# A change to a kernel

A Trainium2 kernel in Tile for eight cores. Each change is traced through the code before it is run; then its result is given, and at the end why.

## The inputs

From the reference program:

~~~python
kernel_name = 'mk_xattn_ffn_d1_seqx_r4_f4103c'
~~~

The reference program's inputs, by name, type and shape, before any split over the cores:

~~~text
x: bfloat16 [4, 512, 512]
ctx_512: bfloat16 [4, 512, 128]
L0_xattn_W_k: bfloat16 [128, 128]
L0_xattn_b_k: bfloat16 [128]
L0_xattn_ln_gamma: bfloat16 [512]
L0_xattn_ln_beta: bfloat16 [512]
L0_ffn_Wg: bfloat16 [8, 512]
L0_ffn_W1: bfloat16 [8, 352, 512]
L0_ffn_W2: bfloat16 [8, 352, 512]
L0_ffn_W3: bfloat16 [8, 512, 352]
~~~

## The kernel

This version passes the check below.

~~~python
from contextlib import ExitStack
import concourse.bass as bass
from concourse import mybir
from concourse.libnrt import (
    TRN2_NUM_CORES_PER_NODE,
    CoreAddress,
    get_dma_mask_from_physical,
    logical_to_physical_core_id,
)
from concourse.masks import make_identity
BF = mybir.dt.bfloat16
F32 = mybir.dt.float32
ALU = mybir.AluOpType
ACTF = mybir.ActivationFunctionType
AX = mybir.AxisListType
C = 48
NJ = C // 16
HS = [(0, 128), (128, 128), (256, 96)]
PARTS = [[(0, 512)], [(0, 256), (256, 512)]]
GROUP = [list(range(8))]
def input_shard_spec():
    return {
        "x": (("core_a", "core_b"), "hbm", None),
        "ctx_512": (("core_a", "core_b"), None, None),
    }
def kernel(tc, ins, outs):
    nc = tc.nc
    x, ctx = ins["x"], ins["ctx_512"]
    wk, gam, bet = ins["L0_xattn_W_k"], ins["L0_xattn_ln_gamma"], ins["L0_xattn_ln_beta"]
    wg, w1, w2, w3 = (ins["L0_ffn_" + n] for n in ("Wg", "W1", "W2", "W3"))
    out = outs[0]
    with tc.sbuf_pool(name="sb", bufs=1) as sb, ExitStack() as stack, tc.sbuf_pool(name="wk", bufs=2) as wp, \
            tc.psum_pool(name="ps", bufs=2) as ps:
        ctxn = sb.tile([128, 4, 128], BF, name="ctxn")
        nc.sync.dma_start(out=ctxn[:], in_=ctx[0].rearrange("(p c) d -> p c d", c=4))
        xin = sb.tile([128, 2, 512], BF, name="xin")
        xv = x[0].rearrange("(t p) d -> p t d", p=128)
        nc.scalar.dma_start(out=xin[:, 0], in_=xv[:, 0])
        wkn = sb.tile([128, 128], BF, name="wkn")
        nc.sync.dma_start(out=wkn[:], in_=wk[:, :])
        nc.scalar.preload_act_table_set("natural_log_exp_and_others")
        nc.sync.dma_start(out=xin[:, 1], in_=xv[:, 1])
        gb = sb.tile([128, 2, 512], BF, name="gb")
        nc.sync.dma_start(out=gb[:, 0], in_=gam[:].partition_broadcast(128))
        nc.sync.dma_start(out=gb[:, 1], in_=bet[:].partition_broadcast(128))
        wgn = sb.tile([8, 512], BF, name="wgn")
        nc.sync.dma_start(out=wgn[:], in_=wg[:, :])
        wr = [sb.tile([128, 3, 512], BF, name=f"wr{i}") for i in range(2)]
        w3r = sb.tile([128, 4, 352], BF, name="w3r")
        def load_expert(e, wr, w3r):
            one = bass.ds(e, 1)
            for i, w in enumerate((w1, w2)):
                nc.sync.dma_start(out=wr[i][:, 0:2], in_=w[one, 0:256].rearrange("e (i p) d -> p (e i) d", p=128))
                nc.sync.dma_start(out=wr[i][:96, 2], in_=w[one, 256:352].rearrange("e p d -> (e p) d"))
            nc.sync.dma_start(out=w3r[:], in_=w3[one].rearrange("e (k p) h -> p (e k) h", p=128))
        load_expert(nc.sync.partition_id(), wr, w3r)
        idb = sb.tile([128, 128], BF, name="idb")
        make_identity(nc, idb[:])
        mean = sb.tile([128, 128], BF, name="mean")
        nc.vector.memset(mean[:], 1.0 / 512)
        flag = sb.tile([1, 9], mybir.dt.int32, name="flag")
        wsrc = sb.tile([128, 512], BF, name="wsrc")
        nc.vector.memset(wsrc[:], 0.0)
        mhalf = sb.tile([128, 1], F32, name="mhalf")
        nc.gpsimd.memset(mhalf[:], -0.5)
        tri = sb.tile([128, 128], BF, name="tri")
        nc.gpsimd.memset(tri[:], 1.0)
        nc.gpsimd.affine_select(out=tri[:], in_=tri[:], compare_op=ALU.is_gt, fill=0.0, base=0,
                                pattern=[[1, 128]], channel_multiplier=-1)
        iota = sb.tile([128, C], BF, name="iota")
        nc.gpsimd.iota(iota[:], pattern=[[1, C]], base=1, channel_multiplier=0,
                       allow_small_or_imprecise_dtypes=True)
        def pst(shape, dt, tag):
            return ps.tile(shape, dt, tag=tag, name=tag)
        def copy(eng, dst, src):
            if eng is nc.scalar:
                eng.copy(dst, src)
            else:
                eng.tensor_copy(dst, src)
        cc = sb.tile([128, 4, 128], BF, name="cc")
        am = sb.tile([128, 128], BF, name="am")
        cT = sb.tile([128, 4, 128], BF, name="cT")
        bT = sb.tile([128, 4, 128], BF, name="bT")
        bTg = sb.tile([128, 4, 128], BF, name="bTg")
        wgh = sb.tile([128, 2, 4, 8], BF, name="wgh")
        xTs = [sb.tile([128, 4, 128], BF, name=f"xT{t}") for t in range(2)]
        def cp(row):
            return row.rearrange("q (p c) -> q c p", c=4)
        def warm(n, cols=256):
            w_ps = pst([128, 512], F32, "y")
            for _ in range(n):
                nc.tensor.matmul(w_ps[:, :cols], lhsT=mean[:], rhs=wsrc[:, :cols], start=True, stop=True)
        def x_t(t):
            xt_ps = pst([128, 4, 128], BF, "tp")
            for c in range(4):
                nc.tensor.transpose(xt_ps[:, c], xin[:, t, c::4], idb[:])
            nc.scalar.copy(xTs[t][:], xt_ps[:])
        def keys():
            cT_ps = pst([128, 4, 128], BF, "tp")
            for c in range(4):
                nc.tensor.transpose(cT_ps[:, c], ctxn[:, c], idb[:])
            mc_ps = pst([128, 1], F32, "y")
            for c in range(4):
                nc.tensor.matmul(mc_ps[:], lhsT=ctxn[:, c], rhs=mean[:, 0:1], start=(c == 0), stop=(c == 3))
            m_ps = pst([128, 128], F32, "y")
            for c in range(4):
                nc.tensor.matmul(m_ps[:], lhsT=mean[:], rhs=ctxn[:, c], start=(c == 0), stop=(c == 3))
            mc = sb.tile([128, 1], F32, name="mc")
            nc.vector.tensor_copy(mc[:], mc_ps[:])
            nc.vector.tensor_scalar(cT[:], cT_ps[:], mc[:], None, ALU.subtract)
            nc.vector.tensor_tensor(cc[:], ctxn[:], m_ps[:].unsqueeze(1).broadcast_to([128, 4, 128]), ALU.subtract)
            T0.bn()
            a_ps = pst([128, 128], F32, "y")
            nc.tensor.matmul(a_ps[:], lhsT=wkn[:], rhs=wkn[:], start=True, stop=True)
            nc.scalar.copy(am[:], a_ps[:])
            x_t(0)
            b_ps = pst([128, 512], F32, "b")
            nc.tensor.matmul(b_ps[:], lhsT=am[:], rhs=cT[:].rearrange("d c p -> d (c p)"), start=True, stop=True)
            router_t()
            bv = b_ps[:].rearrange("d (c p) -> d c p", c=4)
            nc.scalar.copy(bT[:], bv)
            nc.vector.tensor_mul(bTg[:], bv, cp(gb[:, 0]))
        wgr = sb.tile([128, 4, 8], BF, name="wgr")
        def router_t():
            wg_ps = pst([128, 4, 8], BF, "tp")
            for c in range(4):
                nc.tensor.transpose(wg_ps[:, c], wgn[:, c::4], idb[:8, :8])
            nc.vector.tensor_copy(wgr[:], wg_ps[:])
        def router_w():
            wm_ps = pst([128, 8], F32, "y")
            for c in range(4):
                nc.tensor.matmul(wm_ps[:], lhsT=mean[:], rhs=wgr[:, c], start=(c == 0), stop=(c == 3))
            wgc = sb.tile([128, 4, 8], F32, name="wgc")
            nc.vector.tensor_tensor(wgc[:], wgr[:], wm_ps[:].unsqueeze(1).broadcast_to([128, 4, 8]), ALU.subtract)
            nc.vector.tensor_copy(wgh[:, 0], wgc[:])
            nc.vector.tensor_tensor(wgh[:, 1], wgc[:], wgh[:, 0], ALU.subtract)
        xr = [sb.tile([128, 8, 4, C], BF, name=f"xr{t}") for t in range(2)]
        yr = [[sb.tile([128, NJ, d1 - d0], BF, name=f"yr{t}{i}") for i, (d0, d1) in enumerate(PARTS[t])]
              for t in range(2)]
        oall = [[sb.tile([128, 8, d1 - d0], BF, name=f"oall{t}{i}") for i, (d0, d1) in enumerate(PARTS[t])]
                for t in range(2)]
        for o in oall[0] + oall[1]:
            nc.gpsimd.memset(o[:].bitcast(F32), 0.0)
        cl = stack.enter_context(tc.collective(
            replica_groups=GROUP, sems=10, shared_outs=[b[:] for b in (*xr, *yr[0], *yr[1], *oall[0], *oall[1])]))
        eps2 = sb.tile([128, 1], F32, name="eps2")
        nc.vector.memset(eps2[:], 1e-5)
        def rsqrt(out, var, eps, eng):
            if eng is nc.scalar:
                nc.scalar.activation(out[:], var[:], ACTF.Ln, bias=eps)
                nc.scalar.activation(out[:], out[:], ACTF.Exp, scale=-0.5)
                return
            nc.gpsimd.tensor_scalar(out[:], var[:], eps, None, ALU.add)
            nc.gpsimd.tensor_tensor(out[:], out[:], mhalf[:], ALU.pow)
        class Tok:
            def __init__(self, t):
                self.t = t
                self.xT, self.xi = xTs[t], xin[:, t]
            def new(self, name, shape, dt=F32):
                setattr(self, name, sb.tile(shape, dt, name=f"{name}_{self.t}"))
                return getattr(self, name)
            def bn(self):
                st, mv = self.new("st", [128, 6]), self.new("mv", [128, 2])
                nc.vector.bn_stats(st[:], self.xi)
                nc.vector.bn_aggr(mv[:], st[:])
                nc.vector.tensor_scalar(self.new("eb", [128, 1])[:], mv[:, 1:2], 512e-6, 512e-6 * 1e-5,
                                        ALU.mult, ALU.add)
                nc.vector.tensor_scalar(self.new("nm2", [128, 1])[:], mv[:, 0:1], -1.0, -1.0 / 512,
                                        ALU.mult, ALU.add)
            def u(self):
                u_ps = pst([128, 128], F32, "y")
                for c in range(4):
                    nc.tensor.matmul(u_ps[:], lhsT=cc[:, c], rhs=self.xT[:, c], start=(c == 0), stop=(c == 3))
                nc.scalar.copy(self.new("us", [128, 128], BF)[:], u_ps[:])
            def s(self):
                self.s_ps, self.g_ps = pst([128, 512], F32, "a"), pst([128, 512], F32, "b")
                for dst, m in ((self.s_ps, bT), (self.g_ps, bTg)):
                    nc.tensor.matmul(dst[:], lhsT=self.us[:], rhs=m[:].rearrange("d c p -> d (c p)"),
                                     start=True, stop=True)
            def sx(self):
                sx_ps = pst([128, 8], F32, "y")
                for i in range(2):
                    for c in range(4):
                        nc.tensor.matmul(sx_ps[:], lhsT=self.xT[:, c], rhs=wgh[:, i, c],
                                         start=(i + c == 0), stop=(i + c == 4))
                nc.vector.tensor_copy(self.new("sxs", [128, 8])[:], sx_ps[:])
            def sq(self):
                junk, ssq = self.new("junk", [128, 512], BF), self.new("ssq", [128, 1])
                nc.scalar.activation(junk[:], self.s_ps[:], ACTF.Square, scale=512 ** -0.5, accum_out=ssq[:])
                rsqrt(self.new("rs", [128, 1]), ssq, self.eb[:], nc.scalar)
            def center(self):
                nc.gpsimd.tensor_scalar(self.new("xc", [128, 512])[:], self.xi, self.nm2[:], None, ALU.add)
            def z(self):
                nc.vector.scalar_tensor_tensor(self.new("zs", [128, 4, 128])[:],
                                               self.g_ps[:].rearrange("t (c p) -> t c p", c=4), self.rs[:],
                                               cp(gb[:, 1]), ALU.mult, ALU.add)
            def mx(self):
                nc.vector.tensor_reduce(self.new("nmx", [128, 1])[:], self.zs[:].rearrange("t c p -> t (c p)"),
                                        AX.X, ALU.max, negate=True)
            def ex(self):
                nc.scalar.activation(self.new("es", [128, 4, 128], BF)[:], self.zs[:], ACTF.Exp, bias=self.nmx[:],
                                     accum_out=self.new("den", [128, 1])[:])
            def et(self):
                self.et_ps = pst([128, 4, 128], BF, "tp")
                for c in range(4):
                    nc.tensor.transpose(self.et_ps[:, c], self.es[:, c], idb[:])
            def x1(self):
                ri = self.new("ri", [128, 1])
                nc.vector.reciprocal(ri[:], self.den[:])
                x1 = self.new("xs1", [128, 512])
                nc.vector.scalar_tensor_tensor(cp(x1[:]), self.es[:], ri[:], cp(self.xc[:]), ALU.mult, ALU.add)
            def se(self, eng):
                eT = self.new("eT", [128, 4, 128], BF)
                copy(eng, eT[:], self.et_ps[:])
                self.se_ps = pst([128, 8], F32, "y")
                for c in range(4):
                    nc.tensor.matmul(self.se_ps[:], lhsT=eT[:, c], rhs=wgh[:, 0, c], start=(c == 0), stop=(c == 3))
            def sq2(self, eng):
                ssq = self.new("ssq2", [128, 1])
                nc.scalar.activation(self.junk[:], self.xs1[:], ACTF.Square, scale=512 ** -0.5, accum_out=ssq[:])
                rsqrt(self.new("r2", [128, 1]), ssq, eps2[:], eng)
            def xn(self):
                xn = self.new("xns", [128, 512], BF)
                for k in (slice(0, 256), slice(256, 512)):
                    nc.scalar.mul(xn[:, k], self.xs1[:, k], self.r2[:])
            def sc(self):
                sc, m8, sel = self.new("scs", [128, 8]), self.new("m8", [128, 8]), self.new("sel", [128, 8], BF)
                nc.vector.scalar_tensor_tensor(sc[:], self.se_ps[:], self.ri[:], self.sxs[:], ALU.mult, ALU.add)
                nc.vector.max(m8[:], sc[:])
                nc.vector.tensor_scalar(sel[:], sc[:], m8[:, 1:2], None, ALU.is_ge)
                self.rk_ps = pst([128, 8], F32, "y")
                nc.tensor.matmul(self.rk_ps[:], lhsT=tri[:], rhs=sel[:], start=True, stop=True)
            def scm(self):
                nc.vector.tensor_scalar(self.new("scd", [128, 8])[:], self.scs[:], self.m8[:, 0:1], None, ALU.subtract)
            def p(self, eng):
                rp = self.new("rp", [128, 8])
                nc.vector.scalar_tensor_tensor(rp[:], self.rk_ps[:], 1.0, self.sel[:], ALU.add, ALU.mult)
                eng.tensor_tensor(self.new("P", [128, 8, C], BF)[:],
                                  iota[:].unsqueeze(1).broadcast_to([128, 8, C]),
                                  rp[:].unsqueeze(2).broadcast_to([128, 8, C]), ALU.is_equal)
            def ee(self):
                nc.scalar.activation(self.new("ees", [128, 8])[:], self.scd[:], ACTF.Exp, scale=self.r2[:])
            def d(self, ks, tags, engs):
                xs = self.xs if ks[0] else self.new("xs", [128, 8, 4, C], BF)
                for k, tag, eng in zip(ks, tags, engs):
                    d_ps = pst([128, 8, C], F32, tag)
                    nc.tensor.matmul(d_ps[:], lhsT=self.xns[:, k * 128:(k + 1) * 128], rhs=self.P[:],
                                     start=True, stop=True)
                    copy(eng, xs[:, :, k], d_ps[:])
                if ks[-1] < 3:
                    return
                recv, dst = cl.sems[self.t], xr[self.t]
                n = cl.remote_dma_broadcast_einops(dst[:], xs[:], remote_sem=recv, rearrange="R p S k c -> S p R k c")
                cl.wait_inc(recv, n, acquire=[dst[:]])
            def gate(self):
                wu, wsm, w = self.new("wu", [128, 8]), self.new("wsm", [128, 1]), self.new("w", [128, 8])
                nc.vector.scalar_tensor_tensor(wu[:], self.ees[:], 1.0, self.sel[:], ALU.mult, ALU.mult,
                                               accum_out=wsm[:])
                nc.vector.reciprocal(wsm[:], wsm[:])
                nc.vector.tensor_scalar(w[:], wu[:], wsm[:], 0.5, ALU.mult, ALU.mult)
            def pwm(self, eng):
                eng.tensor_tensor(self.new("pw", [128, NJ, 8, 16], BF)[:],
                                  self.P[:].rearrange("p e (j c) -> p j e c", j=NJ),
                                  self.w[:].unsqueeze(1).unsqueeze(3).broadcast_to([128, NJ, 8, 16]), ALU.mult)
            def gate_t(self, eng):
                pt_ps = pst([128, NJ, 128], BF, "tp")
                for j in range(NJ):
                    nc.tensor.transpose(pt_ps[:, j], self.pw[:, j].rearrange("p e c -> p (e c)"), idb[:])
                copy(eng, self.new("pwT", [128, NJ, 128], BF)[:], pt_ps[:])
        wT = [sb.tile([128, 4, 352], BF, name=f"wT{i}") for i in range(2)]
        w3T = sb.tile([128, 3, 512], BF, name="w3T")
        def w12(i, m, eng, wr=wr, wT=wT):
            h0, hs = HS[i]
            t_ps = pst([128, 4, 128], BF, "tp")
            for k in range(4):
                nc.tensor.transpose(t_ps[:, k, :hs], wr[m][:hs, i, k * 128:(k + 1) * 128], idb[:hs, :hs])
            copy(eng, wT[m][:, :, h0:h0 + hs], t_ps[:, :, :hs])
        def w3t(i, eng, w3r=w3r, w3T=w3T):
            h0, hs = HS[i]
            t_ps = pst([128, 4, 128], BF, "tp")
            for k in range(4):
                nc.tensor.transpose(t_ps[:hs, k], w3r[:, k, h0:h0 + hs], idb[:])
            copy(eng, w3T[:hs, i], t_ps[:hs].rearrange("p a b -> p (a b)"))
        def glu1(a, tmp):
            nc.scalar.activation(tmp[:, 0], a, ACTF.Tanh, scale=0.5)
            nc.vector.scalar_tensor_tensor(tmp[:, 1], tmp[:, 0], 1.0, a, ALU.add, ALU.mult)
        def glu2(out, b, tmp):
            nc.vector.tensor_mul(out, tmp[:, 1], b)
        def count():
            c_ps = pst([1, 16], F32, "y")
            for t in range(2):
                nc.tensor.matmul(c_ps[:, t * 8:(t + 1) * 8], lhsT=mean[:, 0:1], rhs=T[t].sel[:], start=True, stop=True)
            over = sb.tile([1, 16], F32, name="over")
            nc.vector.tensor_scalar(over[:], c_ps[:], C / 512, None, ALU.is_gt)
            nc.vector.tensor_tensor(flag[:, 1:9], over[:, 0:8], over[:, 8:16], ALU.max)
            nc.vector.tensor_reduce(flag[:, 0:1], over[:], AX.X, ALU.max)
        def overflow():
            with tc.If(any_over > 0):
                xT2 = sb.tile([128, 4, 2, 128], BF, name="xT2")
                wo = [sb.tile([128, 8], F32, name=f"wo{t}") for t in range(2)]
                for t in range(2):
                    nc.vector.scalar_tensor_tensor(wo[t][:], T[t].rp[:], C + 0.5, T[t].w[:], ALU.is_gt, ALU.mult)
                    x_ps = pst([128, 4, 128], BF, "tp")
                    for k in range(4):
                        nc.tensor.transpose(x_ps[:, k], T[t].xns[:, k * 128:(k + 1) * 128], idb[:])
                    nc.vector.tensor_copy(xT2[:, :, t], x_ps[:])
                wr2 = [sb.tile([128, 3, 512], BF, name=f"wr2{i}") for i in range(2)]
                w3r2 = sb.tile([128, 4, 352], BF, name="w3r2")
                wT2 = [sb.tile([128, 4, 352], BF, name=f"wT2{i}") for i in range(2)]
                w3T2 = sb.tile([128, 3, 512], BF, name="w3T2")
                hT2 = sb.tile([128, 3, 256], BF, name="hT2")
                sg2 = sb.tile([128, 2, 256], F32, name="sg2")
                with tc.For_i(0, 8, 1) as e:
                    with tc.If(nc.values_load(flag[0:1, bass.ds(e + 1, 1)], min_val=0, max_val=1) > 0):
                        load_expert(e, wr2, w3r2)
                        for i in range(3):
                            w12(i, 0, nc.scalar, wr2, wT2)
                            w12(i, 1, nc.vector, wr2, wT2)
                            w3t(i, nc.vector, w3r2, w3T2)
                        for i, (h0, hs) in enumerate(HS):
                            ab = pst([128, 512], F32, "a"), pst([128, 512], F32, "b")
                            for dst, m in zip(ab, wT2):
                                for k in range(4):
                                    nc.tensor.matmul(dst[:hs, :256], lhsT=m[:, k, h0:h0 + hs],
                                                     rhs=xT2[:, k].rearrange("p t c -> p (t c)"),
                                                     start=(k == 0), stop=(k == 3))
                            glu1(ab[0][:hs, :256], sg2[:hs])
                            glu2(hT2[:hs, i], ab[1][:hs, :256], sg2[:hs])
                        for t in range(2):
                            y_ps = pst([128, 512], F32, "y")
                            for i, (h0, hs) in enumerate(HS):
                                nc.tensor.matmul(y_ps[:], lhsT=hT2[:hs, i, t * 128:(t + 1) * 128], rhs=w3T2[:hs, i],
                                                 start=(i == 0), stop=(i == 2))
                            nc.vector.scalar_tensor_tensor(T[t].xs1[:], y_ps[:], wo[t][:, bass.ds(e, 1)], T[t].xs1[:],
                                                           ALU.mult, ALU.add)
        class Ffn:
            def __init__(self, t):
                self.t = t
                self.xv = xr[t][:].rearrange("p r k (j c) -> p k j r c", j=NJ)
                self.hT = sb.tile([128, 3, 8 * C], BF, name=f"hT{t}")
                self.ps, self.tmp = {}, {}
            def h(self, i, m):
                h0, hs = HS[i]
                ps = self.ps[i, m] = pst([128, 8 * C], F32, "ab"[m])
                for k in range(4):
                    nc.tensor.matmul(ps[:hs], lhsT=wT[m][:, k, h0:h0 + hs], rhs=self.xv[:, k],
                                     start=(k == 0), stop=(k == 3))
            def g1(self, i):
                hs = HS[i][1]
                tmp = self.tmp[i] = wp.tile([128, 2, 8 * C], F32, name="sg")
                glu1(self.ps[i, 0][:hs], tmp[:hs])
            def g2(self, i):
                hs = HS[i][1]
                glu2(self.hT[:hs, i], self.ps[i, 1][:hs], self.tmp[i][:hs])
            def g(self, i):
                self.g1(i)
                self.g2(i)
            def y(self, part, d0, d1, engs):
                ys = sb.tile([128, NJ, d1 - d0], BF, name=f"ys{self.t}{part}")
                tiles = {}
                def mm(j, i):
                    hs = HS[i][1]
                    nc.tensor.matmul(tiles[j][:, :d1 - d0], lhsT=self.hT[:hs, i, j * 128:(j + 1) * 128],
                                     rhs=w3T[:hs, i, d0:d1], start=(i == 0), stop=(i == 2))
                for js in ((0, 1), (2,)):
                    for j in js:
                        tiles[j] = pst([128, 512], F32, "y")
                        mm(j, 0)
                        mm(j, 1)
                    for j in js:
                        mm(j, 2)
                        copy(engs[j], ys[:, j], tiles[j][:, :d1 - d0])
                dst, recv = yr[self.t][part], cl.sems[2 + 2 * self.t + part]
                n = cl.remote_dma_broadcast_einops(
                    dst[:].rearrange_multi_partition("(r c) j d -> r c j d", c=16),
                    ys[:].rearrange_multi_partition("(s c) j d -> s c j d", c=16), remote_sem=recv,
                    rearrange="R S c j d -> S R c j d")
                cl.wait_inc(recv, n, acquire=[dst[:]])
        def gather(dst, src, recv):
            for arm in tc.SwitchCoreId([mybir.EngineType.Pool], n=TRN2_NUM_CORES_PER_NODE):
                chip = arm.logical - arm.logical % 8
                addr = [CoreAddress.from_physical(logical_to_physical_core_id(chip + r, arm.node_id_4))
                        for r in range(8)]
                phys = [logical_to_physical_core_id(chip + r, arm.node_id_4) for r in range(8)]
                me = arm.logical % 8
                cl.remote_dma(dst[:, me], src[:], remote_sem=recv, pid=addr[0].pnc, routing_id=addr[0].rid,
                              dma_engine_mask=get_dma_mask_from_physical(phys[me], phys[0]))
                if me == 0:
                    n = sum(bin(get_dma_mask_from_physical(p, phys[0])).count("1") for p in phys)
                    cl.wait_inc(recv, n, acquire=[dst[:]])
        def combine(t, part):
            d0, d1 = PARTS[t][part]
            f_ps = pst([128, 512], F32, "y")
            for j in range(NJ):
                nc.tensor.matmul(f_ps[:, :d1 - d0], lhsT=T[t].pwT[:, j], rhs=yr[t][part][:, j],
                                 start=(j == 0), stop=(j == NJ - 1))
            fo = sb.tile([128, d1 - d0], BF, name=f"fo{t}{part}")
            nc.vector.scalar_tensor_tensor(fo[:], f_ps[:, :d1 - d0], T[t].nm2[:], T[t].xs1[:, d0:d1],
                                           ALU.subtract, ALU.add)
            o = oall[t][part]
            gather(o, fo, cl.sems[6 + 2 * t + part])
            ov = out.rearrange("b (h t p) d -> t p (b h) d", h=2, t=2)[t]
            for r in (0, 4):
                nc.sync.dma_start(out=ov[:, r:r + 4, d0:d1], in_=o[:, r:r + 4])
        V, A = nc.vector, nc.scalar
        T0, T1 = T = [Tok(0), Tok(1)]
        F0, F1 = Ffn(0), Ffn(1)
        stack.enter_context(tc.manual_schedule(
            engines={mybir.EngineType.PE, mybir.EngineType.Activation, mybir.EngineType.DVE}))
        G = nc.gpsimd
        warm(8)
        keys()
        T0.u()
        x_t(1)
        router_w()
        T0.s()
        T0.sq()
        T1.u()
        T1.bn()
        T0.center()
        T0.z()
        w12(0, 0, A)
        w12(0, 1, A)
        T1.s()
        T0.mx()
        T0.sx()
        T1.sx()
        warm(5)
        T0.ex()
        T1.sq()
        T1.center()
        T0.et()
        warm(5)
        T0.x1()
        T0.se(V)
        warm(4)
        T0.sq2(A)
        T0.sc()
        warm(5)
        T0.xn()
        nc.scalar.preload_act_table_set("exp_and_others")
        T0.p(V)
        T1.z()
        T0.d((0, 1, 2, 3), "abab", (A, V, A, V))
        T1.mx()
        T0.scm()
        T0.ee()
        T1.ex()
        w12(1, 0, A)
        w12(1, 1, V)
        warm(8)
        T1.et()
        T1.x1()
        w12(2, 0, A)
        F0.h(0, 0)
        T1.se(V)
        T1.sq2(G)
        F0.h(0, 1)
        T1.sc()
        F0.g1(0)
        F0.h(1, 0)
        T1.xn()
        T1.p(V)
        F0.g2(0)
        w12(2, 1, V)
        F0.h(1, 1)
        F0.g1(1)
        T0.gate()
        T0.pwm(G)
        T1.d((0, 1), "yy", (A, A))
        F0.g2(1)
        F0.h(2, 0)
        T1.scm()
        T1.ee()
        T1.d((2, 3), "yy", (A, V))
        F0.g1(2)
        w3t(0, A)
        w3t(1, A)
        F0.h(2, 1)
        F0.g2(2)
        w3t(2, V)
        T1.gate()
        T1.pwm(G)
        count()
        T0.gate_t(V)
        F0.y(0, 0, 512, (A, V, A))
        any_over = nc.values_load(flag[0:1, 0:1], min_val=0, max_val=1)
        overflow()
        F1.h(0, 0)
        F1.h(0, 1)
        F1.g(0)
        F1.h(1, 0)
        F1.h(1, 1)
        F1.g(1)
        T1.gate_t(V)
        combine(0, 0)
        F1.h(2, 0)
        F1.h(2, 1)
        F1.g(2)
        F1.y(0, 0, 256, (A, V, A))
        F1.y(1, 256, 512, (A, V, A))
        combine(1, 0)
        combine(1, 1)
~~~

## The check

Each version is built for the chip and then run in the instruction-level simulator with its race detector on. The run must end, and the outputs must be finite and agree with the reference within bounds. A version can fail by a data race, a semaphore race, a deadlock, NaN or inf, wrong values, a read of memory that it has not written, or a refusal by the build. The simulator fills memory that was never written with NaN and refuses most reads of bytes that still belong to an earlier tile. Tile gives a tile its slot at its first write; tiles of one tag take their slots in the order in which the code first writes them, while other ready work may be reordered; a deadlock over slots is found when the kernel is built.

## Change 1, to the kernel above

~~~diff
--- before.py
+++ after.py
@@ -105,11 +105,10 @@
             m_ps = pst([128, 128], F32, "y")
             for c in range(4):
                 nc.tensor.matmul(m_ps[:], lhsT=mean[:], rhs=ctxn[:, c], start=(c == 0), stop=(c == 3))
-            mc = sb.tile([128, 1], F32, name="mc")
-            nc.vector.tensor_copy(mc[:], mc_ps[:])
-            nc.vector.tensor_scalar(cT[:], cT_ps[:], mc[:], None, ALU.subtract)
+            nc.vector.tensor_scalar(cT[:], cT_ps[:], mc_ps[:], None, ALU.subtract)
             nc.vector.tensor_tensor(cc[:], ctxn[:], m_ps[:].unsqueeze(1).broadcast_to([128, 4, 128]), ALU.subtract)
             T0.bn()
+            T0.stats()
             a_ps = pst([128, 128], F32, "y")
             nc.tensor.matmul(a_ps[:], lhsT=wkn[:], rhs=wkn[:], start=True, stop=True)
             nc.scalar.copy(am[:], a_ps[:])
@@ -142,7 +141,7 @@
         for o in oall[0] + oall[1]:
             nc.gpsimd.memset(o[:].bitcast(F32), 0.0)
         cl = stack.enter_context(tc.collective(
-            replica_groups=GROUP, sems=10, shared_outs=[b[:] for b in (*xr, *yr[0], *yr[1], *oall[0], *oall[1])]))
+            replica_groups=GROUP, sems=13, shared_outs=[b[:] for b in (*xr, *yr[0], *yr[1], *oall[0], *oall[1])]))
         eps2 = sb.tile([128, 1], F32, name="eps2")
         nc.vector.memset(eps2[:], 1e-5)
         def rsqrt(out, var, eps, eng):
@@ -162,6 +161,8 @@
             def bn(self):
                 st, mv = self.new("st", [128, 6]), self.new("mv", [128, 2])
                 nc.vector.bn_stats(st[:], self.xi)
+            def stats(self):
+                st, mv = self.st, self.mv
                 nc.vector.bn_aggr(mv[:], st[:])
                 nc.vector.tensor_scalar(self.new("eb", [128, 1])[:], mv[:, 1:2], 512e-6, 512e-6 * 1e-5,
                                         ALU.mult, ALU.add)
@@ -187,7 +188,8 @@
             def sq(self):
                 junk, ssq = self.new("junk", [128, 512], BF), self.new("ssq", [128, 1])
                 nc.scalar.activation(junk[:], self.s_ps[:], ACTF.Square, scale=512 ** -0.5, accum_out=ssq[:])
-                rsqrt(self.new("rs", [128, 1]), ssq, self.eb[:], nc.scalar)
+            def rsq(self):
+                rsqrt(self.new("rs", [128, 1]), self.ssq, self.eb[:], nc.scalar)
             def center(self):
                 nc.gpsimd.tensor_scalar(self.new("xc", [128, 512])[:], self.xi, self.nm2[:], None, ALU.add)
             def z(self):
@@ -287,7 +289,7 @@
         def glu2(out, b, tmp):
             nc.vector.tensor_mul(out, tmp[:, 1], b)
         def count():
-            c_ps = pst([1, 16], F32, "y")
+            c_ps = pst([1, 16], F32, "tp")
             for t in range(2):
                 nc.tensor.matmul(c_ps[:, t * 8:(t + 1) * 8], lhsT=mean[:, 0:1], rhs=T[t].sel[:], start=True, stop=True)
             over = sb.tile([1, 16], F32, name="over")
@@ -355,35 +357,34 @@
             def g(self, i):
                 self.g1(i)
                 self.g2(i)
-            def y(self, part, d0, d1, engs):
+            def y(self, part, d0, d1, engs, tags):
                 ys = sb.tile([128, NJ, d1 - d0], BF, name=f"ys{self.t}{part}")
                 tiles = {}
                 def mm(j, i):
                     hs = HS[i][1]
                     nc.tensor.matmul(tiles[j][:, :d1 - d0], lhsT=self.hT[:hs, i, j * 128:(j + 1) * 128],
                                      rhs=w3T[:hs, i, d0:d1], start=(i == 0), stop=(i == 2))
-                for js in ((0, 1), (2,)):
-                    for j in js:
-                        tiles[j] = pst([128, 512], F32, "y")
-                        mm(j, 0)
-                        mm(j, 1)
-                    for j in js:
-                        mm(j, 2)
-                        copy(engs[j], ys[:, j], tiles[j][:, :d1 - d0])
+                for j in range(NJ):
+                    tiles[j] = pst([128, 512], F32, tags[j])
+                    mm(j, 0)
+                    mm(j, 1)
+                for j in range(NJ):
+                    mm(j, 2)
+                    copy(engs[j], ys[:, j], tiles[j][:, :d1 - d0])
                 dst, recv = yr[self.t][part], cl.sems[2 + 2 * self.t + part]
                 n = cl.remote_dma_broadcast_einops(
                     dst[:].rearrange_multi_partition("(r c) j d -> r c j d", c=16),
                     ys[:].rearrange_multi_partition("(s c) j d -> s c j d", c=16), remote_sem=recv,
                     rearrange="R S c j d -> S R c j d")
                 cl.wait_inc(recv, n, acquire=[dst[:]])
-        def gather(dst, src, recv):
+        def gather(dst, src, recv, sent):
             for arm in tc.SwitchCoreId([mybir.EngineType.Pool], n=TRN2_NUM_CORES_PER_NODE):
                 chip = arm.logical - arm.logical % 8
                 addr = [CoreAddress.from_physical(logical_to_physical_core_id(chip + r, arm.node_id_4))
                         for r in range(8)]
                 phys = [logical_to_physical_core_id(chip + r, arm.node_id_4) for r in range(8)]
                 me = arm.logical % 8
-                cl.remote_dma(dst[:, me], src[:], remote_sem=recv, pid=addr[0].pnc, routing_id=addr[0].rid,
+                cl.remote_dma(dst[:, me], src[:], remote_sem=recv, local_sem=sent, pid=addr[0].pnc, routing_id=addr[0].rid,
                               dma_engine_mask=get_dma_mask_from_physical(phys[me], phys[0]))
                 if me == 0:
                     n = sum(bin(get_dma_mask_from_physical(p, phys[0])).count("1") for p in phys)
@@ -398,10 +399,11 @@
             nc.vector.scalar_tensor_tensor(fo[:], f_ps[:, :d1 - d0], T[t].nm2[:], T[t].xs1[:, d0:d1],
                                            ALU.subtract, ALU.add)
             o = oall[t][part]
-            gather(o, fo, cl.sems[6 + 2 * t + part])
+            gather(o, fo, cl.sems[6 + 2 * t + part], cl.sems[10 + t + part])
             ov = out.rearrange("b (h t p) d -> t p (b h) d", h=2, t=2)[t]
-            for r in (0, 4):
-                nc.sync.dma_start(out=ov[:, r:r + 4, d0:d1], in_=o[:, r:r + 4])
+            n = 1 if t == 0 else 2
+            for r in range(0, 8, n):
+                nc.sync.dma_start(out=ov[:, r:r + n, d0:d1], in_=o[:, r:r + n])
         V, A = nc.vector, nc.scalar
         T0, T1 = T = [Tok(0), Tok(1)]
         F0, F1 = Ffn(0), Ffn(1)
@@ -415,6 +417,7 @@
         router_w()
         T0.s()
         T0.sq()
+        T0.rsq()
         T1.u()
         T1.bn()
         T0.center()
@@ -425,23 +428,25 @@
         T0.mx()
         T0.sx()
         T1.sx()
+        T1.stats()
         warm(5)
         T0.ex()
         T1.sq()
         T1.center()
         T0.et()
-        warm(5)
+        warm(4)
         T0.x1()
-        T0.se(V)
+        T0.se(A)
         warm(4)
         T0.sq2(A)
         T0.sc()
-        warm(5)
+        warm(4)
         T0.xn()
+        T1.rsq()
+        T0.p(V)
+        T0.d((0, 1, 2, 3), "abab", (A, V, A, V))
         nc.scalar.preload_act_table_set("exp_and_others")
-        T0.p(V)
         T1.z()
-        T0.d((0, 1, 2, 3), "abab", (A, V, A, V))
         T1.mx()
         T0.scm()
         T0.ee()
@@ -449,10 +454,10 @@
         w12(1, 0, A)
         w12(1, 1, V)
         warm(8)
+        F0.h(0, 0)
         T1.et()
         T1.x1()
         w12(2, 0, A)
-        F0.h(0, 0)
         T1.se(V)
         T1.sq2(G)
         F0.h(0, 1)
@@ -470,20 +475,20 @@
         T1.d((0, 1), "yy", (A, A))
         F0.g2(1)
         F0.h(2, 0)
+        w3t(0, V)
+        F0.g1(2)
+        T1.d((2, 3), "yy", (A, A))
         T1.scm()
         T1.ee()
-        T1.d((2, 3), "yy", (A, V))
-        F0.g1(2)
-        w3t(0, A)
         w3t(1, A)
         F0.h(2, 1)
+        w3t(2, V)
         F0.g2(2)
-        w3t(2, V)
         T1.gate()
         T1.pwm(G)
         count()
-        T0.gate_t(V)
-        F0.y(0, 0, 512, (A, V, A))
+        T0.gate_t(A)
+        F0.y(0, 0, 512, (A, V, A), "yyb")
         any_over = nc.values_load(flag[0:1, 0:1], min_val=0, max_val=1)
         overflow()
         F1.h(0, 0)
@@ -491,13 +496,13 @@
         F1.g(0)
         F1.h(1, 0)
         F1.h(1, 1)
+        T1.gate_t(A)
         F1.g(1)
-        T1.gate_t(V)
         combine(0, 0)
         F1.h(2, 0)
         F1.h(2, 1)
         F1.g(2)
-        F1.y(0, 0, 256, (A, V, A))
-        F1.y(1, 256, 512, (A, V, A))
+        F1.y(0, 0, 256, (A, V, A), "yya")
+        F1.y(1, 256, 512, (A, V, A), "bab")
         combine(1, 0)
         combine(1, 1)
~~~

### Trace

1. The diff in order.
- `keys`: `mc` goes, `mc_ps[:]` becomes the scalar operand, and `T0.stats()` is added.
- `sems=10` becomes 13.
- `bn` splits into `bn` and `stats`; `sq` splits into `sq` and `rsq`.
- `c_ps` moves from tag y to tp.
- `Ffn.y` takes tags and opens three tiles before closing any.
- `gather` passes `local_sem=sent` from `cl.sems[10 + t + part]`.
- Output DMAs are cut finer.
- Schedule: `T1.stats`, `T0.rsq` and `T1.rsq` are placed; `T0.d` moves ahead of `T1.z`; `F0.h(0, 0)` ahead of `T1.et`; `w3t`, `T1.scm`, `T1.ee` and `gate_t` move; some engines change; three warm counts change.

2. `nc.vector.tensor_scalar(cT[:], cT_ps[:], mc_ps[:], None, ALU.subtract)`. Are two PSUM inputs legal on the Vector engine? The Trainium skill's PSUM page allows one tensor input from PSUM and says that pointer scalars do not count. `mc_ps` is a `[128, 1]` F32 scalar and `cT_ps` is the only tensor. Its four matmuls end with `stop=(c == 3)` before the read. The y slot of `mc_ps` is now freed by this instruction, and `a_ps` is the third y tile. Before the DVE reads `mc_ps`, PE needs only the cT transposes, mc and m, so no cycle forms.

3. Names from the split methods. T0: `bn` makes `st` and `mv`, and `stats` follows at once with `eb` and `nm2`. `T0.sq()` is followed by `T0.rsq()`, and `T0.z` reads `rs` later. T1: `T1.bn()`, then `T1.stats()` after `T1.sx()`, before `T1.center()` reads `nm2`. `T1.sq()` creates `ssq`; `T1.rsq()` comes after `T0.xn()` and before `T1.z()`. Every read has an earlier write under the same name.

4. Activation tables. `T1.rsq` uses Ln and Exp. Its place is before `preload_act_table_set("exp_and_others")`, so `natural_log_exp_and_others` is still active. After the preload come Exp, Tanh, Square, `mul` and copies, the same functions as before. `T1.sq2(G)` takes its power on Pool.

5. `T0.d` before `T1.z`: can tag b lock up? The b tiles in write order are `b_ps`, T0 `g_ps`, T1 `g_ps`, then `d_ps` for k=1 and k=3. T1 `g_ps` is read by `T1.z`, now behind both V copies of `T0.d` on the in-order DVE. k=1 takes the slot of T0 `g_ps`, freed by `T0.z`. For k=3 one slot belongs to T1 `g_ps` and the other to k=1. Strict rotation would give k=3 the T1 `g_ps` slot: matmul k=3 would wait on `T1.z`, which waits behind copy k=3, a cycle. Allocation takes slots from a free pool, however, so k=3 can take the slot of k=1 once V has copied it, and that copy precedes copy k=3 on DVE. No cycle under free-pool allocation.

6. Tag a in the same block: T0 `s_ps` is freed by `T0.sq`, T1 `s_ps` by `T1.sq`, both earlier on Activation. Matmuls k=0 and k=2 find slots. `F0.h(0, 0)` then needs a slot from the k=0 or k=2 copy on A, both earlier.

7. `F0.h(0, 0)` before `T1.et`. PE now stalls for `xr[0]` before transposing `T1.es`. Can a peer's send depend on that transpose? The sends need T0.d only, whose matmuls and copies are earlier on every core. `wT` row block 0 was written by `w12(0, 0, A)` and `w12(0, 1, A)`. No cross-core cycle.

8. Tag y around `T0.se(A)`: `se_ps`, a warm tile, `rk_ps`, a warm tile. `T0.sc` frees `se_ps`, `T0.p` frees `rk_ps`. A runs `T0.ex`, `T1.sq`, the eT copy, `sq2`, `xn`, `T1.rsq`; the eT copy needs only `T0.et`. In order.

9. The middle block. PE: `F0.h(2, 0)`, `w3t(0)`, T1.d k=2,3, `w3t(1)`, `F0.h(2, 1)`, `w3t(2)`. DVE: the w3t(0) copy, the second half of g1(2), scm, the w3t(2) copy, g2(2), gate. A: Tanh, two d copies, `ee`, the w3t(1) copy. `ee` reads `scd`, written by `T1.scm` before it. The y slots for k=2,3 come from k=0,1, copied by A earlier. The sg tile of i=2 reuses that of i=0, freed by `F0.g2(0)`. `T1.xs` exists from the first call, since `ks[0]` is 2 in the second. The w3t(2) transposes are after `F0.h(2, 1)` on PE, and that product is read by g2 after the w3t(2) copy. No loop.

10. `count` on tp: a `[1, 16]` F32 tile fits the tag's bank. Four tags times two is 8 banks, unchanged. Its two matmuls each complete alone in disjoint columns. DVE reads it into `over` before `gate_t` needs more than the second slot. `T0.gate_t(A)` needs `pw` from Pool and nothing later on A.

11. `F0.y` with "yyb": tiles 0 and 1 in y, tile 2 in b. The b tile of `F0.h(2, 1)` is freed by g2(2), already needed for hT. All six partial matmuls run, then `mm(j, 2)` and copy for j=0,1,2. Three open groups sit in three banks, so no `start` clears another's bits. `F1.y` "yya": y is free once the combine(0,0) DVE read ends; a is freed by g1. "bab": tiles 0 and 2 take both b slots, one freed by `F1.g(2)`; tile 1 takes a. Part 0's copies come first on A and V. No more than two tiles per tag stay open.

12. `T1.gate_t(A)` between `F1.h(1, 1)` and `F1.g(1)`: A copies pwT, then runs Tanh; `pw` comes from T1.gate and Pool before the overflow block. `combine(1, ·)` reads `pwT` much later.

13. Semaphore indices. The d calls use 0 and 1; y uses 2, 4, 5; the gather receives use 6, 8, 9; `sent` is 10 for (0,0), 11 for (1,0), 12 for (1,1). All are below 13, with no sharing. Nothing waits on 10 to 12, so no wait can be met by the wrong increment. Does the source need protection? `fo` has its own name in a bufs=1 pool and is never rewritten. What the collective's exit does with a semaphore whose increments nobody awaited is in lines not printed; this stays open.

14. Output slices: t=0 gives r=0..7 in widths of 1; t=1 gives r=0,2,4,6 in widths of 2. Each covers all 8 rows of `o` once, after `acquire=[dst[:]]` on the receiver.

15. Weighing. Operands, tables, names, banks and output coverage close. Two residues remain: the b slot of step 5, closed by free-pool allocation, and the unawaited `local_sem` increments, which could be a semaphore race at teardown. The riskiest new access is the k=3 `d_ps` in tag b, closed by the V copy of k=1 that frees its slot ahead on DVE. The forecast is a pass, with deadlock or a semaphore race as the alternatives.

Verdict before the run: it passes the check (chance of passing: 70 in 100).

### Result

The version failed with a semaphore race.

~~~text
concourse.bass_interp.WorkerRaceCondition: Worker process crashed during simulation: 2 (exit code 1), 3 (exit code 1), 4 (exit code 1), 5 (exit code 1), 6 (exit code 1), 7 (exit code 1), 8 (exit code 1)
Worker 2 raised bass_rust.SemaphoreRace: Pool (I-2821) clears semaphore 111:collective_10_88 from 16 to 0 but is not ordered after these increments of it, which may then land after it:
Pool (I-831) (incremented it to 16)
(The other workers' errors are in this exception's `raised`, and on stderr.)
~~~

## Trying a fix

Steps 13 and 15 found it: on worker 2, Pool I-831 raises semaphore 111, `collective_10_88`, likely slot 10, to 16 through `local_sem=sent`; unannounced, it races the clear, I-2821. The increment needs a wait or must go. `fo` is never rewritten, so all three `sent` slots go.

~~~diff
--- before.py
+++ after.py
@@ -142,5 +142,5 @@
             nc.gpsimd.memset(o[:].bitcast(F32), 0.0)
         cl = stack.enter_context(tc.collective(
-            replica_groups=GROUP, sems=13, shared_outs=[b[:] for b in (*xr, *yr[0], *yr[1], *oall[0], *oall[1])]))
+            replica_groups=GROUP, sems=10, shared_outs=[b[:] for b in (*xr, *yr[0], *yr[1], *oall[0], *oall[1])]))
         eps2 = sb.tile([128, 1], F32, name="eps2")
         nc.vector.memset(eps2[:], 1e-5)
@@ -378,5 +378,5 @@
                     rearrange="R S c j d -> S R c j d")
                 cl.wait_inc(recv, n, acquire=[dst[:]])
-        def gather(dst, src, recv, sent):
+        def gather(dst, src, recv):
             for arm in tc.SwitchCoreId([mybir.EngineType.Pool], n=TRN2_NUM_CORES_PER_NODE):
                 chip = arm.logical - arm.logical % 8
@@ -385,5 +385,5 @@
                 phys = [logical_to_physical_core_id(chip + r, arm.node_id_4) for r in range(8)]
                 me = arm.logical % 8
-                cl.remote_dma(dst[:, me], src[:], remote_sem=recv, local_sem=sent, pid=addr[0].pnc, routing_id=addr[0].rid,
+                cl.remote_dma(dst[:, me], src[:], remote_sem=recv, pid=addr[0].pnc, routing_id=addr[0].rid,
                               dma_engine_mask=get_dma_mask_from_physical(phys[me], phys[0]))
                 if me == 0:
@@ -400,5 +400,5 @@
                                            ALU.subtract, ALU.add)
             o = oall[t][part]
-            gather(o, fo, cl.sems[6 + 2 * t + part], cl.sems[10 + t + part])
+            gather(o, fo, cl.sems[6 + 2 * t + part])
             ov = out.rearrange("b (h t p) d -> t p (b h) d", h=2, t=2)[t]
             n = 1 if t == 0 else 2
~~~

With `local_sem` gone, no unannounced increment is left; the sends have the form of the passing kernel, and core 0 still waits on `recv` before its output reads. The highest slot index used is 9, below 10. The new schedule, tile tags and output slices stay, and the build accepted their slots. What remains is a second fault hidden behind the crash, such as a wrong value, which looks unlikely. Chance of passing: 90 in 100.

The patched version passed the check.

The run confirms that without `local_sem` the check passes, with the new schedule, tags and output slices kept; nothing was run on a chip. The patch cures the fault by removing the unannounced increments. It gives up the sender-side signal, which nothing read. Lowering `sems` to 10 was not tested alone. That the semaphore is slot 10 stays a reading of its name. No other place in the printed code needs mending.

## Why change 1 failed

At the end of a Tile kernel every announced count is waited for; this rule comes from the tools' source. A `cl.wait_inc` makes the announcement, and none names `sent`. Before the change the gather's send raised, of `cl.sems`, only `recv`, which core 0 announces for the sends of all eight cores.

In the printed code nothing reads `sent`, and `fo` is never rewritten; the harm that the message names is that the increments may land after the clear (not run on a chip).

The trace in hindsight. Step 13 reached the place and tested one form of a semaphore race. It wrote "Nothing waits on 10 to 12, so no wait can be met by the wrong increment", but another form, the one reported here, is a clear that is not ordered after an increment. The step then set the exit aside as lines not printed, and step 15 ranked it as a residue.

The contrast was in print: every `recv` has a `cl.wait_inc(recv, n, acquire=[dst[:]])`, for the gather only in the arms with `me == 0`, while the new `sent` has none.

The count in step 2 holds only within `keys`: `warm(8)` opened a y tile before it, so `a_ps` is the fourth overall. Step 1 miscounts: the diff changes two warm counts, each from 5 to 4, not three. Nothing turned on either. The deadlock named as an alternative in step 15 is not a second fault, since the patched version keeps the same order of `T0.d` and `T1.z` and passed.

To carry over. When a remote DMA gains a `local_sem`, look for the `wait_inc` that announces its count on the sending core, even if nothing reads the semaphore, because the clear at the end must be ordered after the increments. If nothing needs the signal, leave it out.
